# A change to a kernel

A Trainium2 kernel in raw Bass. Each change is traced through the code before it is run; then its result is given, and at the end why.

## The inputs

From the reference program:

~~~python
kernel_name = 'mk_vit_tower_d1_tok_img512_r4_b5b8f3'
~~~

The reference program's inputs, by name, type and shape:

~~~text
x: float32 [64, 112, 112, 3]
L0_tok_conv_w: float32 [16, 16, 15, 128]
L0_tok_conv_b: float32 [128]
L0_tok_gamma: float32 [128]
L0_tok_beta: float32 [128]
L0_tok_dense_w: float32 [128, 128]
L0_tok_dense_b: float32 [128]
L0_attn_gamma: float32 [128]
L0_attn_w_qkv: float32 [128, 1536]
L0_attn_w_out: float32 [512, 128]
L0_ffn_Wg: float32 [128, 8]
L0_ffn_W1: float32 [8, 128, 512]
L0_ffn_b1: float32 [8, 512]
L0_ffn_W2: float32 [8, 512, 128]
L0_ffn_b2: float32 [8, 128]
~~~

## The kernel

This version passes the check below. Parts that the changes do not touch are left out, as marked.

~~~python
from contextlib import ExitStack
import numpy as np
import concourse.bass as bass
from concourse import mybir
F32 = mybir.dt.float32
F32R = mybir.dt.float32r
F16 = mybir.dt.float16
ALU = mybir.AluOpType
ACT = mybir.ActivationFunctionType
AX_X = mybir.AxisListType.X
D = 128
N = 49
IMAGES = 64
GROUPS = 8
GI = IMAGES // GROUPS
T = GI * N
TOKENS = IMAGES * N
PATCH, SIDE, CH = 16, 7, 3
K_CONV = 960
KC = 8
KP = K_CONV // KC
PARTS = 4
PC = KC // PARTS
PAIRS = 4
HD = 64
QT = T // 4
EXPERTS, DFF = 8, 512
FC = EXPERTS * DFF // D
W1_PART = EXPERTS * DFF // GROUPS
TAB = 64
LOG_SCALE = 2.0 ** 20
RMS_FLOOR = (1e-8 ** 2 / D) * 1e-5
C_IDENT, C_CENTRE, C_HEADS, C_HEADROWS, C_NEGID, C_COS, C_SIN = 0, 128, 256, 384, 512, 561, 610
C_WIDTH = C_SIN + 49
V_CONVB, V_GAMMA, V_BETA, V_DENSEB, V_ATTNG, V_B1, V_B2 = 0, 1, 2, 3, 4, 5, 37
V_WIDTH = 45
def vit_tower(nc, patches, shifted_w, vectors, dense_w, w_qkv, w_out, w_gate, w1, w2, consts, out):
    with ExitStack() as ctx:
        def sem(name):
            return ctx.enter_context(nc.semaphore(name))
        def sb(name, shape, dt=F32, scope=ctx):
            return scope.enter_context(nc.sbuf_tensor(name, shape, dt))
        psum = ctx.enter_context(nc.psum_tensor("psum", [128, 8, 512], F32))
# ... lines 44 to 133 left out
                def next_patches(g):
                    for c in range(PARTS):
                        sp.wait_ge(conv_done, (g - 1) * (PARTS) + c + 1)
                        sp.dma_start(patch[:, PC * c:PC * c + PC, :],
                                     patches[bass.ds(g, 1), :, PC * c:PC * c + PC, :].rearrange("a p c t -> p (a c) t")).then_inc(patch_in[c], 16)
# ... lines 139 to 150 left out
                def leave_conv(g):
                    act.wait_ge(conv_done, (g + 1) * (PARTS))
                    if not (isinstance(g, int) and g == 0):
                        act.wait_ge(var1_done, g)
                    nc.scalar.activation(square[:, :], Y, ACT.Square, bias=conv_bc[:, 0:1]).then_inc(y_out, 1)
                    if not (isinstance(g, int) and g == 0):
                        act.wait_ge(y_normed_done, g)
                    nc.scalar.activation(y[:, :], Y, ACT.Identity, bias=conv_bc[:, 0:1]).then_inc(y_out, 1)
                def norm1(g):
                    act.wait_ge(var1_done, g + 1)
                    nc.scalar.activation(log1[:, :], VAR1, ACT.Ln, bias=eps_conv).then_inc(log1_done, 1)
                    act.wait_ge(log1_done, g + 1)
                    nc.scalar.activation(rstd1[:, :], log1[:, :], ACT.Exp, scale=-0.5).then_inc(rstd1_done, 1)
                def leave_dense(g):
                    act.wait_ge(dense_done, 2 * g + 1)
                    nc.scalar.activation(square2[:, :], CENTRED, ACT.Square, bias=dense_bc[:, 0:1]).then_inc(square2_done, 1)
                    act.wait_ge(dense_done, 2 * g + 2)
                    nc.scalar.activation(residual[:, bass.ds(g * T, T)], PLAIN, ACT.Identity, bias=dense_b[:, 0:1]).then_inc(residual_done, 1)
                def norm2(g):
                    act.wait_ge(floored_done, g + 1)
                    nc.scalar.activation(log2[:, :], floored[:, :], ACT.Ln, scale=LOG_SCALE).then_inc(log2_done, 1)
                    act.wait_ge(log2_done, g + 1)
                    if not (isinstance(g, int) and g == 0):
                        act.wait_ge(normed_done, g)
                    nc.scalar.activation(rstd2[:, :], log2[:, :], ACT.Exp, scale=-0.5, bias=ln_shift).then_inc(rstd2_done, 1)
                def split_w1(i):
                    here = bass.ds(i * W1_PART, W1_PART)
                    nc.scalar.activation(w1_hi[:, here], w1_raw[:, here], ACT.Copy).then_inc(w1_hi_done, 1)
# ... lines 179 to 240 left out
                def scale1(g):
                    dve.wait_ge(rstd1_done, g + 1)
                    dve.wait_ge(y_out, 2 * g + 2)
                    if not (isinstance(g, int) and g == 0):
                        dve.wait_ge(dense_done, 2 * g)
                    nc.vector.tensor_tensor(y_normed[:, :], y[:, :], rstd1[:, :], ALU.mult).then_inc(y_normed_done, 1)
                def scale2(g):
                    dve.wait_ge(var2_done, g + 1)
                    if not (isinstance(g, int) and g == 0):
                        dve.wait_ge(log2_done, g)
                    nc.vector.tensor_scalar(floored[:, :], VAR2, RMS_FLOOR, None, ALU.max).then_inc(floored_done, 1)
                    dve.wait_ge(rstd2_done, g + 1)
                    nc.vector.scalar_tensor_tensor(out=normed[:, bass.ds(g * T, T)], in0=CENTRED, scalar=dense_bc[:, 0:1],
                                                   in1=rstd2[:, :], op0=ALU.add, op1=ALU.mult).then_inc(normed_done, 1)
# ... lines 255 to 284 left out
                def conv(g, first, last):
                    if first == 0 and not (isinstance(g, int) and g == 0):
                        pe.wait_ge(y_out, 2 * g)
                    for c in range(first, last):
                        if c % PC == 0:
                            pe.wait_ge(patch_in[c // PC], 16 * g + 16)
                            if isinstance(g, int) and g == 0:
                                pe.wait_ge(conv_ready, c // PC + 1)
                        mm = pe.matmul(Y, conv_w[:, c, :], patch[:, c, :], start=(c == 0), stop=(c == KC - 1))
                        if c % PC == PC - 1:
                            mm.then_inc(conv_done, 1)
                def variance1(g):
                    pe.wait_ge(y_out, 2 * g + 1)
                    if not (isinstance(g, int) and g == 0):
                        pe.wait_ge(log1_done, g)
                    pe.matmul(VAR1, ones_mean[:, :], square[:, :], start=True, stop=True).then_inc(var1_done, 1)
                def dense(g):
                    pe.wait_ge(y_normed_done, g + 1)
                    if not (isinstance(g, int) and g == 0):
                        pe.wait_ge(normed_done, g)
                    pe.matmul(CENTRED, dense_c[:, :], y_normed[:, :], start=True, stop=True).then_inc(dense_done, 1)
                    if not (isinstance(g, int) and g == 0):
                        pe.wait_ge(residual_done, g)
                    pe.matmul(PLAIN, dense_g[:, :], y_normed[:, :], start=True, stop=True).then_inc(dense_done, 1)
                def variance2(g):
                    pe.wait_ge(square2_done, g + 1)
                    if not (isinstance(g, int) and g == 0):
                        pe.wait_ge(floored_done, g)
                    pe.matmul(VAR2, ones_mean[:, :], square2[:, :], start=True, stop=True).then_inc(var2_done, 1)
# ... lines 314 to 335 left out
        with ExitStack() as own:
# ... lines 337 to 402 left out
            WIDE = N + 1
            BANK_QK, BANK_SCORES, BANK_V = (RING, RING + 1), RING + 2, RING + 2
            K, Q = 0, 1
            V_ITEMS = GROUPS * GI // 2
            def images(tile, width=N):
                return tile[:, 0:GI * width].rearrange("p (b n) -> p b n", b=GI)
            def before(g, j, back):
                return (g, j - back) if j >= back else (g - 1, j - back + PAIRS)
            def v_item(g, j, odd):
                return (g, j + 1, odd) if j < 3 else (g + 1, 0, 1 - odd)
            def known(g):
                return isinstance(g, int)
            def exists(pair_or_group):
                g = pair_or_group[0] if isinstance(pair_or_group, tuple) else pair_or_group
                return not known(g) or 0 <= g < GROUPS
            LAST = GROUPS - 1
            def out_bank(g):
                return RING + 1 if known(g) and g == LAST else X0
            def spread_bank(g, i):
                if known(g) and g >= LAST - 1:
                    return ((RING, RING + 2), (LG, OUT))[g - (LAST - 1)][i]
                return X0
            FIRST, PAST = 3, GROUPS - 1
            def all_slots(engine, slot, past):
                for g in range(FIRST):
                    for j in range(PAIRS):
                        slot(g, j, g % 2)
                with engine.Fori(FIRST, PAST - 1, 2) as g:
                    for later in range(2):
                        for j in range(PAIRS):
                            slot(g + later, j, (FIRST + later) % 2)
                for g in range(PAST, past):
                    for j in range(PAIRS):
                        slot(g, j, g % 2)
# ... lines 437 to 514 left out
                def project_out(g, j):
                    pe.wait_ge(heads_done, PAIRS * g + j + 1)
                    if j == 0 and not (known(g) and (g == 0 or g == LAST)):
                        pe.wait_ge(log3_done, g)
                    mm = pe.matmul(psum[:, out_bank(g), 0:T], wo_sb[:, j, :], heads_out[:, j, :], start=(j == 0), stop=(j == PAIRS - 1))
                    if j == PAIRS - 1:
                        mm.then_inc(attn_done, 1)
                def centre_h(g):
                    pe.wait_ge(h1_done, g + 1)
                    if not (known(g) and g == 0):
                        pe.wait_ge(top_done, g)
                    pe.matmul(psum[:, X1, 0:T], centre, residual[:, bass.ds(g * T, T)], start=True, stop=True).then_inc(centre_done, 1)
                def variance3(g):
                    pe.wait_ge(square3_done, g + 1)
                    if not (known(g) and g == 0):
                        pe.wait_ge(scales_done, min(2 * g, 2 * (LAST - 1)) if known(g) else 2 * g)
                    if known(g) and g == LAST:
                        pe.wait_ge(log3_done, g)
                    pe.matmul(psum[:, X0, 0:T], ones_mean[:, :], square3[:, :], start=True, stop=True).then_inc(var3_done, 1)
                def router(g):
                    pe.wait_ge(ffn_x_done, g + 1)
                    for t in range(4):
                        mm = pe.matmul(psum[0:QT, X1, 8 * t:8 * t + 8], ffn_x[:, t * QT:t * QT + QT], wg_sb[:, :], start=True, stop=True)
                    mm.then_inc(router_done, 1)
                def spread(g, i):
                    pe.wait_ge(diag_done, 2 * g + i + 1)
                    if i and not (known(g) and g >= LAST - 1):
                        pe.wait_ge(scales_done, 2 * g + 1)
                    elif not (known(g) and g >= LAST - 1):
                        pe.wait_ge(h1_done, g + 2)
                    pe.matmul(psum[:, spread_bank(g, i), 0:T], ones[0:QT, :], weight_diag[:, 4 * i:4 * i + 4, :], start=True, stop=True).then_inc(spread_done, 1)
# ... lines 546 to 592 left out
                def high_x(g, odd):
                    if not (known(g) and g < 2):
                        act.wait_ge(proj_done, 4 * PAIRS * (g - 1))
                        act.wait_ge(values_done, GI // 2 * (g - 1))
                    nc.scalar.activation(x_hi[odd][:, :, 0:N], normed[:, bass.ds(g * T, T)].rearrange("p (b n) -> p b n", b=GI),
                                         ACT.Copy).then_inc(x_hi_done, 1)
                def high_q(g, j):
                    act.wait_ge(rope_done, 2 * (PAIRS * g + j) + 2)
                    nc.scalar.activation(q_hi[:, j, :], q_sum[:, j % 2, :], ACT.Copy).then_inc(qk_hi_done, 1)
                def high_k(g, j):
                    n = PAIRS * g + j
                    act.wait_ge(rope_done, 2 * n + 1)
                    if not (known(g) and g == 0):
                        act.wait_ge(logits_done, n - PAIRS + 1)
                    for h in range(2):
                        rows = slice(TAB * h, TAB * h + TAB)
                        nc.scalar.activation(k_hi[rows, j, :, TAB * h:TAB * h + N],
                                             images(k_sum[rows, j % 2, :]), ACT.Copy).then_inc(qk_hi_done, 1)
                def high_values(g, p, odd):
                    act.wait_ge(values_done, GI // 2 * g + p + 1)
                    if not (known(g) and g < 2):
                        act.wait_ge(pv_done, PAIRS * (g - 1))
                    for b in range(2):
                        for h in range(2):
                            src = psum[TAB * b:TAB * b + N, BANK_V, :].rearrange("p (j h d) -> p j h d", j=PAIRS, h=2)
                            nc.scalar.activation(v_hi[odd][TAB * h:TAB * h + N, 2 * p + b, :, HD * h:HD * h + HD],
                                                 src[:, :, h, :], ACT.Copy).then_inc(v_hi_done, 1)
                def exponent(g, j):
                    n = PAIRS * g + j
                    act.wait_ge(logits_done, n + 1)
                    if not (known(g) and n < 2):
                        act.wait_ge(prob_lo_done, n - 1)
                    nc.scalar.activation(prob[:, j % 2, :], psum[:, LG, 0:T], ACT.Exp, scale=HD ** -0.5).then_inc(prob_done, 1)
                    if not (known(g) and n < 2):
                        act.wait_ge(pv_done, n - 1)
                    nc.scalar.activation(prob_hi[:, j % 2, :], psum[:, LG, 0:T], ACT.Exp, scale=HD ** -0.5).then_inc(prob_done, 1)
                def inverse(g, j):
                    n = PAIRS * g + j
                    act.wait_ge(den_done, n + 1)
                    if not (known(g) and n == 0):
                        act.wait_ge(heads_done, n)
                    nc.scalar.activation(inv_den[:, :], psum[:, DEN, 0:T], ACT.Ln).then_inc(log_den_done, 1)
                    act.wait_ge(log_den_done, n + 1)
                    nc.scalar.activation(inv_den[:, :], inv_den[:, :], ACT.Exp, scale=-1.0).then_inc(inv_done, 1)
                def square_h(g):
                    act.wait_ge(centre_done, g + 1)
                    if not (known(g) and g == 0):
                        act.wait_ge(ffn_x_done, g)
                    nc.scalar.activation(square3[:, :], psum[:, X1, 0:T], ACT.Square).then_inc(square3_done, 1)
                def norm3(g):
                    act.wait_ge(var3_done, g + 1)
                    nc.scalar.activation(rstd3[:, :], psum[:, X0, 0:T], ACT.Ln, bias=eps_ln).then_inc(log3_done, 1)
                    act.wait_ge(log3_done, g + 1)
                    nc.scalar.activation(rstd3[:, :], rstd3[:, :], ACT.Exp, scale=-0.5).then_inc(rstd3_done, 1)
                def router_ratio(g):
                    act.wait_ge(small_done, 4 * g + 1)
                    nc.scalar.activation(ratio[:, :], gap[:, :], ACT.Exp).then_inc(ratio_done, 1)
                def keep_input(g):
                    act.wait_ge(ffn_x_done, g + 1)
                    nc.scalar.activation(normed[:, bass.ds(g * T, T)], ffn_x[:, :], ACT.Copy).then_inc(ffn_in_done, 1)
                def keep_scales(g, i):
                    act.wait_ge(spread_done, 2 * g + i + 1)
                    nc.scalar.activation(scales[:, bass.ds(g, 1), i * T:i * T + T], psum[:, spread_bank(g, i), 0:T].unsqueeze(1), ACT.Copy).then_inc(scales_done, 1)
# ... lines 656 to 693 left out
                def low_x(g, odd):
                    dve.wait_ge(x_hi_done, g + 1)
                    if not (known(g) and g < 2):
                        dve.wait_ge(proj_done, 4 * PAIRS * (g - 1))
                        dve.wait_ge(values_done, GI // 2 * (g - 1))
                    nc.vector.tensor_tensor(x_lo[odd][:, :, 0:N], normed[:, bass.ds(g * T, T)].rearrange("p (b n) -> p b n", b=GI),
                                            x_hi[odd][:, :, 0:N].bitcast(F32), ALU.subtract).then_inc(x_lo_done, 1)
                def rope(g, j, side):
                    n = PAIRS * g + j
                    for i, table in ((2 * side, cos), (2 * side + 1, sin)):
                        dve.wait_ge(proj_done, 4 * n + i + 1)
                        if not (known(g) and n == 0):
                            dve.wait_ge(rope_done, 2 * n - 1 + side)
                        nc.vector.tensor_tensor(images(term[:, i, :]), images(psum[:, BANK_QK[i % 2], :], WIDE)[:, :, 0:N], table,
                                                ALU.mult).then_inc(term_done[i], 1)
                def low_values(g, p, odd):
                    dve.wait_ge(v_hi_done, 16 * g + 4 * p + 4)
                    for b in range(2):
                        for h in range(2):
                            src = psum[TAB * b:TAB * b + N, BANK_V, :].rearrange("p (j h d) -> p j h d", j=PAIRS, h=2)
                            where = (slice(TAB * h, TAB * h + N), 2 * p + b, slice(None), slice(HD * h, HD * h + HD))
                            done = nc.vector.tensor_tensor(v_lo[odd][where], src[:, :, h, :], v_hi[odd][where], ALU.subtract)
                    done.then_inc(v_lo_done, 1)
                def row_maximum(g, j):
                    n = PAIRS * g + j
                    dve.wait_ge(scores_done, n + 1)
                    if not (known(g) and n < 2):
                        dve.wait_ge(neg_done, n - 1)
                    nc.vector.tensor_reduce(row_max[:, j % 2, :], images(psum[:, BANK_SCORES, :]), AX_X, ALU.max).then_inc(max_done, 1)
                def low_prob(g, j):
                    n = PAIRS * g + j
                    dve.wait_ge(prob_done, 2 * n + 2)
                    if not (known(g) and n < 2):
                        dve.wait_ge(pv_done, n - 1)
                    nc.vector.tensor_tensor(prob_lo[:, j % 2, :], prob[:, j % 2, :], prob_hi[:, j % 2, :], ALU.subtract).then_inc(prob_lo_done, 1)
                def normalise(g, j):
                    n = PAIRS * g + j
                    dve.wait_ge(inv_done, n + 1)
                    dve.wait_ge(pv_done, n + 1)
                    if j == 0 and not (known(g) and g == 0):
                        dve.wait_ge(attn_done, g)
                    nc.vector.tensor_tensor(heads_out[:, j, :], psum[:, OUT, 0:T], inv_den[:, :], ALU.mult).then_inc(heads_done, 1)
                def add_residual(g):
                    dve.wait_ge(attn_done, g + 1)
                    here = residual[:, bass.ds(g * T, T)]
                    nc.vector.tensor_tensor(here, psum[:, out_bank(g), 0:T], here, ALU.add).then_inc(h1_done, 1)
                def norm_ffn(g):
                    dve.wait_ge(rstd3_done, g + 1)
                    if not (known(g) and g == 0):
                        dve.wait_ge(ffn_in_done, g)
                    nc.vector.tensor_tensor(ffn_x[:, :], psum[:, X1, 0:T], rstd3[:, :], ALU.mult).then_inc(ffn_x_done, 1)
                def router_top(g):
                    for t in range(4):
                        done = nc.vector.max(out=top[:, t, :], in_=psum[0:QT, X1, 8 * t:8 * t + 8])
                    done.then_inc(top_done, 1)
                    dve.wait_ge(top_done, g + 1)
                    nc.vector.tensor_tensor(gap[:, :], top[:, :, 1], top[:, :, 0], ALU.subtract).then_inc(small_done, 1)
                def weights_sum(g):
                    dve.wait_ge(ratio_done, g + 1)
                    nc.vector.tensor_scalar(den2[:, :], ratio[:, :], 1.0, None, ALU.add).then_inc(small_done, 1)
                def weights_first(g):
                    dve.wait_ge(small_done, 4 * g + 2)
                    nc.vector.reciprocal(weight[:, 0, :], den2[:, :]).then_inc(small_done, 1)
                def weights_second(g):
                    dve.wait_ge(small_done, 4 * g + 3)
                    nc.vector.tensor_tensor(weight[:, 1, :], weight[:, 0, :], ratio[:, :], ALU.mult).then_inc(small_done, 1)
                def weights_diag(g, i):
                    dve.wait_ge(small_done, 4 * g + 4)
                    nc.vector.tensor_tensor(weight_diag[:, 4 * i:4 * i + 4, :], weight[:, i, :].unsqueeze(2).broadcast_to([QT, 4, QT]),
                                            ident[0:QT, 0:QT].unsqueeze(1).broadcast_to([QT, 4, QT]), ALU.mult).then_inc(diag_done, 1)
                def router_weights(g):
                    weights_sum(g)
                    weights_first(g)
                    weights_second(g)
                    weights_diag(g, 0)
                    weights_diag(g, 1)
                def slot(g, j, odd):
                    weigh_last = j == 0 and exists(g - 3)
                    if weigh_last:
                        weights_sum(g - 3)
                    if exists(g):
                        rope(g, j, K)
                    if j == 1 and exists(g - 3):
                        weights_diag(g - 3, 1)
                    if weigh_last:
                        weights_first(g - 3)
                    if exists(before(g, j, 3)):
                        low_prob(*before(g, j, 3))
                    if weigh_last:
                        weights_second(g - 3)
                    if j == 3 and exists(g - 2):
                        dve.wait_ge(router_done, g - 1)
                    if exists(g - 1):
                        normalise(g - 1, j)
                    if j == 0 and exists(g - 2):
                        add_residual(g - 2)
                    if weigh_last:
                        weights_diag(g - 3, 0)
                    if j == 1 and exists(g + 1):
                        low_x(g + 1, 1 - odd)
                    if j == 2 and exists(g - 2):
                        norm_ffn(g - 2)
                    if j == 3 and exists(g - 2):
                        router_top(g - 2)
                    if exists(g) and exists(v_item(g, j, odd)):
                        low_values(*v_item(g, j, odd))
                    if exists(g):
                        rope(g, j, Q)
                    if exists(before(g, j, 1)):
                        row_maximum(*before(g, j, 1))
                for t in (*x_hi, *x_lo):
                    nc.vector.memset(t[:, :, N:TAB].bitcast(F32), 0.0).then_inc(x_fill, 1)
                low_x(0, 0)
                low_values(0, 0, 0)
                all_slots(dve, slot, GROUPS + 1)
                add_residual(LAST)
                router_weights(LAST - 1)
                norm_ffn(LAST)
                dve.wait_ge(router_done, LAST + 1)
                router_top(LAST)
                router_weights(LAST)
            @block.gpsimd
            def _(pool):
                def rope_sum(g, j, side):
                    n = PAIRS * g + j
                    if not (known(g) and n < 2):
                        pool.wait_ge(low_k_done, 2 * (n - 1))
                        pool.wait_ge(low_q_done, n - 1)
                    pool.wait_ge(term_done[2 * side], n + 1)
                    pool.wait_ge(term_done[2 * side + 1], n + 1)
                    to = (k_sum, q_sum)[side]
                    nc.gpsimd.tensor_tensor(to[:, j % 2, :], term[:, 2 * side, :], term[:, 2 * side + 1, :], ALU.add).then_inc(rope_done, 1)
                def low_k(g, j):
                    n = PAIRS * g + j
                    for h in range(2):
                        rows = slice(TAB * h, TAB * h + TAB)
                        pool.wait_ge(qk_hi_done, 3 * n + 1 + h)
                        if h:
                            pool.wait_ge(low_k_done, 2 * n + 1)
                        nc.gpsimd.tensor_tensor(k_lo[rows, j, :, TAB * h:TAB * h + N], images(k_sum[rows, j % 2, :]),
                                                k_hi[rows, j, :, TAB * h:TAB * h + N], ALU.subtract).then_inc(low_k_done, 1)
                    pool.wait_ge(low_k_done, 2 * n + 2)
                def low_q(g, j):
                    n = PAIRS * g + j
                    pool.wait_ge(rope_done, 2 * n + 2)
                    pool.wait_ge(qk_hi_done, 3 * n + 3)
                    nc.gpsimd.tensor_tensor(q_lo[:, j, :], q_sum[:, j % 2, :], q_hi[:, j, :], ALU.subtract).then_inc(low_q_done, 1)
                def negate(g, j):
                    n = PAIRS * g + j
                    pool.wait_ge(max_done, n + 1)
                    if not (known(g) and n < 2):
                        pool.wait_ge(logits_done, n - 1)
                    nc.gpsimd.tensor_tensor(neg_max[:, j % 2, :].rearrange("p (b n) -> p b n", b=GI),
                                            row_max[:, j % 2, :].unsqueeze(2).broadcast_to([128, GI, N]), neg_id, ALU.mult).then_inc(neg_done, 1)
                def slot(g, j):
                    if exists(before(g, j, 2)):
                        negate(*before(g, j, 2))
                    if exists(before(g, j, 1)):
                        low_q(*before(g, j, 1))
                    if exists(g):
                        rope_sum(g, j, K)
                    if exists(before(g, j, 1)):
                        low_k(*before(g, j, 1))
                    if exists(g):
                        rope_sum(g, j, Q)
                for j in range(PAIRS):
                    slot(0, j)
                with pool.Fori(1, GROUPS) as g:
                    for j in range(PAIRS):
                        slot(g, j)
                slot(GROUPS, 0)
                slot(GROUPS, 1)
        two.close()
        with ExitStack() as own:
            DEPTH = 4
            HIDDEN = 8
            LEAD = 6
            SPLIT_EVERY = 4
            f_hi = sb("f_hi", [128, TOKENS], F32R, own)
            f_lo = sb("f_lo", [128, TOKENS], F32R, own)
            w2_sb = sb("w2_sb", [128, FC, D], F32, own)
            scaled = sb("scaled", [128, DEPTH, 2 * T], F32, own)
            act_out = sb("act_out", [128, DEPTH, 2 * T], F32, own)
            hidden = sb("hidden", [128, HIDDEN, T], F32, own)
            hidden_hi = sb("hidden_hi", [128, 2, T], F32R, own)
            hidden_lo = sb("hidden_lo", [128, 2, T], F32R, own)
            w2_hi = sb("w2_hi", [128, FC // SPLIT_EVERY, D], F32R, own)
            w2_lo = sb("w2_lo", [128, FC // SPLIT_EVERY, D], F32R, own)
            result = sb("result", [128, 2, T], F32, own)
            W2_PARTS = 8
            w2_in = [sem(f"w2_in{i}") for i in range(W2_PARTS)]
            f_hi_done = sem("f_hi_done")
            f_split = sem("f_split")
            up_done = sem("up_done")
            scaled_done = sem("scaled_done")
            gelu_done = sem("gelu_done")
            hidden_done = sem("hidden_done")
            w2_hi_done = sem("w2_hi_done")
            w2_lo_done = sem("w2_lo_done")
            hidden_hi_done = sem("hidden_hi_done")
            hidden_lo_done = sem("hidden_lo_done")
            down_done = sem("down_done")
            result_done = sem("result_done")
            stored = sem("stored")
            SUM = 7
            HIGH_LAG, LOW_LAG = 3, 4
            def in_parts(c):
                return c % SPLIT_EVERY == SPLIT_EVERY - 1
            def part_count(g, c):
                return FC // SPLIT_EVERY * g + c // SPLIT_EVERY
            block = own.enter_context(nc.Block())
            @block.tensor
            def _(pe):
                def up(g, c):
                    n = FC * g + c
                    if c == 0:
                        pe.wait_ge(f_split, g + 1)
                    if not (isinstance(g, int) and n < DEPTH):
                        pe.wait_ge(scaled_done, n - DEPTH + 1)
                    xs = bass.ds(g * T, T)
                    to = psum[:, c % DEPTH, 0:T]
                    ws = slice(c * D, c * D + D)
                    pe.matmul(to, w1_hi[:, ws], f_hi[:, xs], start=True, stop=False)
                    pe.matmul(to, w1_hi[:, ws], f_lo[:, xs], start=False, stop=False)
                    pe.matmul(to, w1_lo[:, ws], f_hi[:, xs], start=False, stop=True).then_inc(up_done, 1)
                def down(g, c):
                    if c == 0 and not (isinstance(g, int) and g == 0):
                        pe.wait_ge(result_done, g)
                    to = psum[:, SUM, 0:T]
                    if in_parts(c):
                        part = part_count(g, c)
                        if isinstance(g, int) and g == 0:
                            pe.wait_ge(w2_lo_done, part + 1)
                        pe.wait_ge(hidden_lo_done, part + 1)
                        w = c // SPLIT_EVERY
                        pe.matmul(to, w2_hi[:, w, :], hidden_hi[:, w % 2, :], start=False, stop=False)
                        pe.matmul(to, w2_hi[:, w, :], hidden_lo[:, w % 2, :], start=False, stop=False)
                        pe.matmul(to, w2_lo[:, w, :], hidden_hi[:, w % 2, :], start=False, stop=(c == FC - 1)).then_inc(down_done, 1)
                        return
                    pe.wait_ge(hidden_done, FC * g + c + 1)
                    if isinstance(g, int) and g == 0 and c % (FC // W2_PARTS) == 0:
                        pe.wait_ge(w2_in[c // (FC // W2_PARTS)], 16)
                    pe.matmul(to, w2_sb[:, c, :], hidden[:, c % HIDDEN, :], start=(c == 0), stop=False).then_inc(down_done, 1)
                for c in range(LEAD):
                    up(0, c)
                for c in range(LEAD, FC):
                    up(0, c)
                    down(0, c - LEAD)
                pe.wait_ge(w2_in[W2_PARTS - 1], 16)
                pe.wait_ge(w2_lo_done, FC // SPLIT_EVERY)
                with pe.Fori(1, GROUPS) as g:
                    for c in range(FC):
                        up(g, c)
                        if c < LEAD:
                            down(g - 1, FC - LEAD + c)
                        else:
                            down(g, c - LEAD)
                for c in range(FC - LEAD, FC):
                    down(GROUPS - 1, c)
            @block.vector
            def _(dve):
                def split(g):
                    here = bass.ds(g * T, T)
                    nc.vector.tensor_copy(f_hi[:, here], normed[:, here]).then_inc(f_hi_done, 1)
                    dve.wait_ge(f_hi_done, g + 1)
                    nc.vector.tensor_tensor(f_lo[:, here], normed[:, here], f_hi[:, here].bitcast(F32), ALU.subtract).then_inc(f_split, 1)
                def scale(g, c):
                    n = FC * g + c
                    dve.wait_ge(up_done, n + 1)
                    if not (isinstance(g, int) and n < DEPTH):
                        dve.wait_ge(gelu_done, n - DEPTH + 1)
                    nc.vector.tensor_tensor(scaled[:, c % DEPTH, :].rearrange("p (i t) -> p i t", i=2),
                                            psum[:, c % DEPTH, 0:T].unsqueeze(1).broadcast_to([128, 2, T]),
                                            scales[:, bass.ds(g, 1), :].rearrange("p a (i t) -> p (a i) t", i=2),
                                            ALU.mult).then_inc(scaled_done, 1)
                def low_w2(w):
                    dve.wait_ge(w2_hi_done, w + 1)
                    c = SPLIT_EVERY * w + SPLIT_EVERY - 1
                    nc.vector.tensor_tensor(w2_lo[:, w, :], w2_sb[:, c, :], w2_hi[:, w, :].bitcast(F32), ALU.subtract).then_inc(w2_lo_done, 1)
                def low_hidden(g, c):
                    part = part_count(g, c)
                    dve.wait_ge(hidden_hi_done, part + 1)
                    if not (isinstance(g, int) and part < 2):
                        dve.wait_ge(down_done, FC * g + c - 2 * SPLIT_EVERY + 1)
                    at = c // SPLIT_EVERY % 2
                    nc.vector.tensor_tensor(hidden_lo[:, at, :], hidden[:, c % HIDDEN, :], hidden_hi[:, at, :].bitcast(F32), ALU.subtract).then_inc(hidden_lo_done, 1)
                def finish(g):
                    dve.wait_ge(down_done, FC * (g + 1))
                    if not (isinstance(g, int) and g == 0):
                        dve.wait_ge(stored, 16 * g)
                    nc.vector.scalar_tensor_tensor(out=result[:, 0, :], in0=psum[:, SUM, 0:T], scalar=b2_sum,
                                                   in1=residual[:, bass.ds(g * T, T)], op0=ALU.add, op1=ALU.add).then_inc(result_done, 1)
                def chunk(g, c):
                    scale(g, c)
                    if isinstance(g, int) and g == 0 and c % SPLIT_EVERY == 2:
                        low_w2(c // SPLIT_EVERY)
                    at = c - LOW_LAG
                    if in_parts(at % FC) and not (isinstance(g, int) and g == 0 and at < 0):
                        low_hidden(g if at >= 0 else g - 1, at % FC)
                split(0)
                for c in range(FC):
                    chunk(0, c)
                    if c == FC // 2:
                        split(1)
                with dve.Fori(1, GROUPS - 1) as g:
                    for c in range(FC):
                        if c == LEAD:
                            finish(g - 1)
                        chunk(g, c)
                        if c == FC // 2:
                            split(g + 1)
                last = GROUPS - 1
                for c in range(FC):
                    if c == LEAD:
                        finish(last - 1)
                    chunk(last, c)
                low_hidden(last, FC - 1)
                finish(last)
            @block.scalar
            def _(act):
                def gelu(g, c):
                    n = FC * g + c
                    act.wait_ge(scaled_done, n + 1)
                    if not (isinstance(g, int) and n < DEPTH):
                        act.wait_ge(hidden_done, n - DEPTH + 1)
                    nc.scalar.activation(act_out[:, c % DEPTH, :], scaled[:, c % DEPTH, :], ACT.Gelu,
                                         bias=vec[:, V_B1 + c:V_B1 + c + 1]).then_inc(gelu_done, 1)
                def high_w2(w):
                    c = SPLIT_EVERY * w + SPLIT_EVERY - 1
                    act.wait_ge(w2_in[c // (FC // W2_PARTS)], 16)
                    nc.scalar.activation(w2_hi[:, w, :], w2_sb[:, c, :], ACT.Copy).then_inc(w2_hi_done, 1)
                def high_hidden(g, c):
                    part = part_count(g, c)
                    act.wait_ge(hidden_done, FC * g + c + 1)
                    if not (isinstance(g, int) and part < 2):
                        act.wait_ge(down_done, FC * g + c - 2 * SPLIT_EVERY + 1)
                    nc.scalar.activation(hidden_hi[:, c // SPLIT_EVERY % 2, :], hidden[:, c % HIDDEN, :], ACT.Copy).then_inc(hidden_hi_done, 1)
                def chunk(g, c):
                    gelu(g, c)
                    if isinstance(g, int) and g == 0 and c % SPLIT_EVERY == 0:
                        high_w2(c // SPLIT_EVERY)
                    at = c - HIGH_LAG
                    if in_parts(at % FC) and not (isinstance(g, int) and g == 0 and at < 0):
                        high_hidden(g if at >= 0 else g - 1, at % FC)
                act.preload_act_table(ACT.Gelu)
                for c in range(FC):
                    chunk(0, c)
                with act.Fori(1, GROUPS) as g:
                    for c in range(FC):
                        chunk(g, c)
                high_hidden(GROUPS - 1, FC - 1)
            @block.gpsimd
            def _(pool):
                def add(g, c):
                    n = FC * g + c
                    pool.wait_ge(gelu_done, n + 1)
                    if not (isinstance(g, int) and n < HIDDEN):
                        pool.wait_ge(down_done, n - HIDDEN + 1)
                    nc.gpsimd.tensor_tensor(hidden[:, c % HIDDEN, :], act_out[:, c % DEPTH, 0:T], act_out[:, c % DEPTH, T:2 * T],
                                            ALU.add).then_inc(hidden_done, 1)
                for c in range(FC):
                    add(0, c)
                with pool.Fori(1, GROUPS) as g:
                    for c in range(FC):
                        add(g, c)
            @block.sync
            def _(sp):
                for i in range(W2_PARTS):
                    part = slice(i * FC // W2_PARTS, (i + 1) * FC // W2_PARTS)
                    sp.dma_start(w2_sb[:, part, :], w2[:, part, :]).then_inc(w2_in[i], 16)
                with sp.Fori(0, GROUPS) as g:
                    sp.wait_ge(result_done, g + 1)
                    sp.dma_start(out[:, bass.ds(g * T, T)], result[:, 0, :]).then_inc(stored, 16)
                sp.wait_ge(stored, 16 * GROUPS)
def _constants():
    c = np.zeros((128, C_WIDTH), np.float32)
    c[:, C_IDENT:C_IDENT + 128] = np.eye(128)
    c[:, C_CENTRE:C_CENTRE + 128] = np.eye(128) - 1.0 / D
    p = np.arange(128)
    same = (p[:, None] // TAB) == (p[None, :] // TAB)
    real = (p % TAB) < N
    c[:, C_HEADS:C_HEADS + 128] = same & real[None, :] & real[:, None]
    c[:, C_HEADROWS:C_HEADROWS + 128] = same & real[:, None]
    c[:, C_NEGID:C_NEGID + N] = -1.0 * ((p[:, None] % TAB) == np.arange(N)[None, :])
    inv_freq = (1.0 / np.float32(10000.0) ** (np.arange(0, HD, 2, dtype=np.float32) / np.float32(HD))).astype(np.float32)
    angle = (inv_freq[(p % HD) // 2][:, None] * np.arange(N, dtype=np.float32)[None, :]).astype(np.float32)
    sign = np.where(p % 2 == 0, -1.0, 1.0)[:, None]
    c[:, C_COS:C_COS + N] = np.cos(angle)
    c[:, C_SIN:C_SIN + N] = sign * np.sin(angle)
    return c
def _patch_order():
    return [(a, b) for a in range(-1, PATCH + 1) for b in range(-1, PATCH + 1)
            if not (a in (-1, PATCH) and b in (-1, PATCH))]
def _layout_patches(x):
    side = SIDE * PATCH
    padded = np.zeros((IMAGES, side + 2, side + 2, CH), x.dtype)
    padded[:, 1:-1, 1:-1] = x
    order = np.array(_patch_order()) + 1
    starts = PATCH * np.arange(SIDE)[:, None]
    rows, columns = starts + order[:, 0], starts + order[:, 1]
    taken = padded[:, rows[:, None, :], columns[None, :, :], :]
    taken = taken.reshape(GROUPS, T, KC, KP)
    return np.ascontiguousarray(taken.transpose(0, 3, 2, 1))
def _layout_conv(w):
    out = np.zeros((5, PATCH + 2, PATCH + 2, CH, D), w.dtype)
    w = w.reshape(PATCH, PATCH, 5, CH, D)
    for s, (dy, dx) in enumerate(((0, 0), (0, -1), (0, 1), (-1, 0), (1, 0))):
        out[s, 1 + dy:1 + dy + PATCH, 1 + dx:1 + dx + PATCH] = w[:, :, s]
    order = np.array(_patch_order()) + 1
    out = out[:, order[:, 0], order[:, 1]].reshape(5, PARTS, PC, KP, D)
    return np.ascontiguousarray(out.transpose(3, 1, 0, 2, 4).reshape(KP, PARTS, 5, PC * D))
def kernel(x, L0_tok_conv_w, L0_tok_conv_b, L0_tok_gamma, L0_tok_beta, L0_tok_dense_w, L0_tok_dense_b,
# ... lines 1106 to 1108 left out
    def arr(a):
        return np.asarray(a)
# ... lines 1111 to 1130 left out
    ins = [nc.dram_tensor(f"in_{k}", v.shape, mybir.dt.from_np(v.dtype), kind="ExternalInput").ap() for k, v in arrays.items()]
    out = nc.dram_tensor("out_0", (D, TOKENS), F32, kind="ExternalOutput").ap()
# ... lines 1133 to 1137 left out
~~~

## The check

Each version is built for the chip and then run in the instruction-level simulator with its race detector on. The run must end, and the outputs must be finite and agree with the reference within bounds. A version can fail by a data race, a semaphore race, a deadlock, NaN or inf, wrong values, a read of memory that it has not written, or a refusal by the build. The simulator fills memory that was never written with NaN and refuses most reads of bytes that still belong to an earlier tile.

## Change 1, to the kernel above

~~~diff
--- before.py
+++ after.py
@@ -896,7 +896,7 @@
             result_done = sem("result_done")
             stored = sem("stored")
             SUM = 7
-            HIGH_LAG, LOW_LAG = 3, 4
+            HIGH_LAG, LOW_LAG = 4, 5
             def in_parts(c):
                 return c % SPLIT_EVERY == SPLIT_EVERY - 1
             def part_count(g, c):
~~~

### Trace

1. The diff has one hunk, one line. `HIGH_LAG` goes 3 → 4: it moves where the scalar `chunk` calls `high_hidden` (writes `hidden_hi[:, 0:2]`, increments `hidden_hi_done`). `LOW_LAG` goes 4 → 5: it moves where the vector `chunk` calls `low_hidden` (writes `hidden_lo[:, 0:2]`, increments `hidden_lo_done`). No shape, bank or buffer size moves.

2. Constants: FC = 8·512/128 = 32, SPLIT_EVERY = 4, so in-parts chunks are c = 3, 7, ..., 31, eight per group and 64 in all. DEPTH = 4, HIDDEN = 8, LEAD = 6.

3. `HIGH_LAG`, scalar queue. `at = c - 4`, and `in_parts(at % FC)` holds at c = 7, 11, ..., 31 (at = 3, ..., 27) and at c = 3 (at = -1, chunk 31 of g-1). In group 0, c = 3 is skipped by `g == 0 and at < 0`. Group 7 reaches c = 31 with at = 27. The tail `high_hidden(GROUPS - 1, FC - 1)` adds chunk 31. Total: 7 in group 0, 8 in each of groups 1 to 7, 1 in the tail = 64. The high side is complete and in part order.

4. Does the later high split stall anything? `high_hidden(0,3)` now follows `gelu(0,7)`, which needs `hidden_done` >= 4. `add(0,3)` has no wait on `down_done` (n < 8). `gelu(0,8)` needs `hidden_done` 5. No circle; this closes.

5. `LOW_LAG`, early trips. `at = c - 5`: c = 8 gives at = 3. `scale(0,8)` needs `up_done` 9 and `gelu_done` 5. PE issues `up(0,8)`, `down(0,2)`, `up(0,9)`, then `down(0,3)`, and the last waits for `hidden_lo_done` 1. `up(0,9)` needs `scaled_done` 6. The low split sits behind scale 8, whose `up(0,8)` PE issues before it blocks on `down(0,3)`. Closed.

6. Low side across a boundary, g = 1. c = 0 gives at = -5, -5 % 32 = 27, so `low_hidden(g - 1, 27)` runs after `scale(1,0)`; c = 4 gives at = -1, chunk 31. PE meets `down(0,27)` after `up(1,1)` and `down(0,31)` after `up(1,5)`; scales 0 and 4 need only up 0 and 4. `finish(g - 1)` at c = 6 needs `down_done` 32g, and chunk 31's low split was issued at c = 4. The boundary closes while a next group exists.

7. Slot reuse: can `hidden[:, 3]`, read late by the low split of chunk 3, be overwritten by `add(0,11)`? That add waits for `down_done` >= 11 - 8 + 1 = 4, thus `down(0,3)`, which waits for `hidden_lo_done` 1. Ordered. `hidden_hi` and `hidden_lo` slots are guarded by `down_done` >= FC*g + c - 7, each in its own split function.

8. Last group on the vector queue: `for c in range(FC)` with `last` = 7. c = 0 gives (6,27), c = 4 gives (6,31), c = 8, 12, ..., 28 give (7,3), ..., (7,23). The loop ends at c = 31 with at = 26, which is not in parts. Chunk 27 would need c = 32. Does the tail supply it? The tail is only `low_hidden(last, FC - 1)`, i.e. (7,31). `low_hidden(7,27)` is never issued. Before the change c = 31 gave at = 27.

9. Count `hidden_lo_done`: group 0 issues c = 8, ..., 28 = 6; groups 1 to 6 issue 8 each = 48; group 7 issues 2 + 6 = 8; tail 1. Total 63, against 64 parts.

10. Does the tail call itself run? It waits for `hidden_hi_done` >= 64 and `down_done` >= 224 + 31 - 8 + 1 = 248. `down(7,23)` needs `hidden_lo_done` 62, which is reached, and brings `down_done` to 248. `add` n = 255 needs `down_done` 248 too, so `high_hidden(7,31)` can run. The tail writes `hidden_lo` slot 7 % 2 = 1 and takes the count to 63.

11. PE then: `down(7,24)` to `down(7,26)` pass. `down(7,27)` has part 62, waits for 63, and passes after the tail. It reads `hidden_lo` slot 6 % 2 = 0, still holding chunk 19's low part: stale but written, and ordered. `hidden_hi` slot 0 holds chunk 27, covered because the tail waited for `hidden_hi_done` 64. The slot 1 rewrite waited for `down_done` 248, so `down(7,23)` had finished. No race.

12. `down(7,31)`: part = 63, `pe.wait_ge(hidden_lo_done, part + 1)` asks for 64. The only incrementer has stopped at 63. `finish(last)` waits for `down_done` 256, reached only through this matmul; the sync queue's last trip waits for `result_done` 8. PE, vector and sync hang.

13. Weighing: the stale low part in step 11 gives slightly wrong sums in a result that is never stored. The missing increment is certain on every schedule, and the earlier groups close without a race. The forecast is a hang at the last `down`.

Verdict before the run: it deadlocks (chance of passing: 2 in 100).

### Result

The version deadlocked.

~~~text
DeadlockException: Deadlock detected!
simulate(): machine quiescent with 11 timeline(s) still parked — deadlock:
  The program has branches, so an instruction said to be still to come may never run.
  Core 0: PE is stuck at I-5799 (Matmult, kernel.py:929): hidden_lo_done (Sem197) is 63 and must be >= 64. Everything found on this core that adds to it has run; DVE I-6322 (TensorTensor, kernel.py:979) is the last in program order.
  Core 0: ACT is stuck at I-6973 (EventSemaphore, just after kernel.py:1030): barrier_Pool_Activation_PE_DVE_SP_release (Sem97) is 0 and must be >= 1. PL I-6982 (EventSemaphore) would add 4, but comes 1 instruction after I-6981, where PL is stuck.
  Core 0: PL is stuck at I-6981 (EventSemaphore): barrier_Pool_Activation_PE_DVE_SP_gather (Sem96) is 1 and must be >= 4. SP I-6978 (Drain) would add 1, but comes 5 instructions after I-7102, where SP is stuck; 2 more instructions would add to it.
  Core 0: DVE is stuck at I-6324 (EventSemaphore, just before kernel.py:984): down_done (Sem198) is 255 and must be >= 256. PE I-5801 (Matmult, kernel.py:931) would add 1, but comes 2 instructions after I-5799, where PE is stuck.
  Core 0: SP is stuck at I-7102 (FusedRegOps, just before kernel.py:1066): result_done (Sem199) is 7 and must be >= 8. DVE I-632
~~~

## Trying a fix

Steps 8, 9 and 12 found it: `hidden_lo_done` is 63 where PE's last in-parts `down` needs 64, because `LOW_LAG` 5 leaves chunk 27 of group 7 unsplit. DVE's `down_done` 255 and SP's `result_done` 7 follow. A repair that keeps `LOW_LAG` 5 can supply that split in the tail, before chunk 31's.

~~~diff
--- before.py
+++ after.py
@@ -1008,4 +1008,5 @@
                         finish(last - 1)
                     chunk(last, c)
+                low_hidden(last, FC - 1 - SPLIT_EVERY)
                 low_hidden(last, FC - 1)
                 finish(last)
~~~

The added call waits for `hidden_hi_done` 63 and `down_done` 244, both reached without chunk 27's own `down`, and fills slot 0. Chunk 31 then fills slot 1 and brings `hidden_lo_done` to 64, in part order. `down(7, 27)` comes after every `up`, so the later split blocks no `scale`. The scalar tail already covers `HIGH_LAG` 4. The residual risk is a fault in the boundary trips that the hang hid, which the recount does not show. Chance of passing: 96 in 100.

The patched version passed the check.

The run confirms that the added split closes the hang and that no other fault showed behind it; the patched version was not run on a chip. It cures the fault: chunk 27's low part in group 7 is really computed before its `down` reads it. The call brings only the two waits inside `low_hidden`, and both lag values stay. The code shows no other place to mend, since the scalar tail already fits `HIGH_LAG` 4.

## Why change 1 failed

The rule comes from the code: a wait needs as many increments as it names. Before the change, `LOW_LAG` 4 protected these lines, because the loop's last trip issued chunk 27's split and the one-call tail had only chunk 31 to add. The Trainium skill's page on debugging hangs lists unsatisfiable semaphore waits as a cause of hangs, so a chip would hang too (not run).

The trace in hindsight. The forecast was right. Steps 8, 9 and 12 decided it. The count of 255 in the message also agrees with steps 10 and 11: `down(7, 27)` passed after the tail.

Step 6 says "scales 0 and 4 need only up 0 and 4", but `scale` also waits for `gelu_done`: 29 at n = 32 and 33 at n = 36. Those counts need `hidden_done` 25 and 29, whose adds need `down_done` 17 and 21, already reached when PE stands before `down(0, 27)`, so the boundary still closes.

The second fault, the stale `hidden_lo` slot read by `down(7, 27)`, is absent from the patched version, where that slot is filled with chunk 27's low part. No deciding step rests on left-out lines.

To carry over. When a lag constant in an unrolled pipeline changes, list what the last group's final trips issue and what the tail after the loop adds, then compare that total with the highest count the consumer waits for. Here a tail that adds only chunk 31 is enough only while `LOW_LAG` is at most 4.
